# A change to a kernel

A Trainium2 kernel in Tile for eight cores. Each change is traced through the code before it is run; then its result is given, and at the end why.

## The inputs

From the reference program:

~~~python
kernel_name = 'mk_xattn_ffn_d2_seqx_r4_c03969'
~~~

The reference program's inputs, by name, type and shape, before any split over the cores:

~~~text
x: bfloat16 [64, 128, 256]
ctx_1024: bfloat16 [64, 128, 256]
L0_xattn_igate_w: bfloat16 [4, 768]
L0_xattn_igate_b: bfloat16 [4]
L0_xattn_fgate_w: bfloat16 [4, 768]
L0_xattn_fgate_b: bfloat16 [4]
L0_xattn_out_w: bfloat16 [256]
L0_ffn_weight: bfloat16 [256, 256]
L1_xattn_Wq: bfloat16 [256, 256]
L1_xattn_Wkv: bfloat16 [256, 512]
L1_ffn_w_gate: bfloat16 [1024, 256]
L1_ffn_w_up: bfloat16 [1024, 256]
L1_ffn_w_down: bfloat16 [256, 1024]
~~~

## The kernel

This version passes the check below.

~~~python
import itertools
from functools import partial as later
from concourse import mybir
from concourse.libnrt import get_dma_mask_from_physical, logical_to_physical_core_id
A = mybir.AluOpType
F = mybir.ActivationFunctionType
X = mybir.AxisListType
ET = mybir.EngineType
BF = mybir.dt.bfloat16
F32 = mybir.dt.float32
F16 = mybir.dt.float16
NB = 8
S = 128
E = 256
NH = 4
DH = 64
INNER = 1024
LN_EPS = 1e-5
NEG = -1.0e30
R16 = 1536.0
POOL = 100
ORDER = (
    14, 0, 0, 14, 15, 13, 0, 13, 14, 1, 0, 1, 0, 14, 1, 16, 1, 14, 0, 16, 0, 1, 3, 116,
    0, 3, 100, 0, 16, 1, 3, 1, 0, 0, 2, 3, 101, 2, 0, 0, 3, 1, 16, 2, 2, 1, 0, 12,
    1, 1, 12, 15, 0, 1, 2, 1, 0, 15, 3, 1, 2, 3, 15, 0, 2, 103, 1, 3, 0, 3, 1, 1,
    2, 102, 2, 0, 3, 1, 2, 2, 1, 1, 3, 1, 15, 2, 15, 16, 3, 1, 2, 3, 16, 2, 0, 0,
    15, 1, 3, 15, 2, 1, 3, 1, 2, 1, 2, 3, 15, 3, 1, 2, 2, 1, 3, 0, 1, 1, 2, 2,
    3, 1, 0, 16, 16, 3, 1, 3, 2, 0, 1, 3, 2, 0, 1, 0, 16, 3, 116, 1, 1, 16, 0, 2,
    0, 1, 0, 0, 1, 2, 0, 3, 1, 2, 0, 101, 2, 1, 2, 101, 1, 2, 2, 101, 0, 2, 2, 3,
    3, 1, 0, 1, 101, 0, 0, 3, 2, 3, 0, 101, 1, 0, 3, 2, 1, 3, 101, 2, 2, 0, 3, 6,
    0, 100, 3, 100, 3, 0, 100, 2, 6, 6, 2, 0, 3, 2, 0, 7, 102, 102, 100, 2, 2, 7, 6, 100,
    3, 0, 7, 102, 3, 3, 6, 0, 3, 100, 4, 6, 2, 3, 6, 2, 3, 7, 103, 4, 103, 102, 4, 5,
    6, 3, 103, 2, 4, 6, 2, 5, 102, 6, 3, 5, 7, 102, 6, 9, 4, 6, 3, 5, 9, 103, 9, 6,
    103, 4, 7, 5, 4, 103, 3, 9, 8, 3, 4, 10, 5, 6, 5, 9, 4, 10, 10, 5, 9, 7, 9, 4,
    5, 7, 11, 5, 10, 11, 11, 9, 10, 5, 4, 5, 11, 9, 7, 4, 5, 9, 10, 11, 7, 4, 10, 5,
    10, 9, 7, 4, 9, 10, 11, 8, 11, 8, 11, 9, 10, 8, 7, 10, 11, 9, 10, 7, 8, 11, 10, 8,
    7, 8, 8, 11, 10, 8, 11, 8, 8, 11, 8, 8, 11, 8,
)
BANKS = (
    7, 0, 2, 6, 4, 6, 3, 2, 0, 6, 2, 0, 4, 0, 3, 6, 0, 2, 6, 4, 0, 7, 6, 4, 7, 3, 6, 0, 2, 6, 5, 4,
    2, 3, 1, 2, 4, 5, 3, 4, 5, 7, 6, 7, 5, 4, 0, 5, 2, 4, 6, 0, 5, 4, 2, 4, 6, 1, 0, 2, 1, 4, 6, 1,
    0, 2, 4, 0, 6, 1, 4, 0, 7, 6, 5, 4, 7, 6, 7, 5, 4, 0, 7, 6, 5, 4, 7, 6, 5, 7, 6, 7,
)
NT = 0
PW = 4
QF = 1e-5 / 127.0
R8 = 192.0
def input_shard_spec():
    shard = (("core_a", "core_b", "hbm"), None, None)
    rows = (("core_a", "core_b", "hbm"), None)
    return {"x": shard, "ctx_1024": shard, "L1_ffn_w_gate": rows, "L1_ffn_w_up": rows,
            "L1_ffn_w_down": (None, ("core_a", "core_b", "hbm"))}
def _phys(arm, rank):
    base = arm.logical - arm.logical % 8
    return logical_to_physical_core_id(base + rank, arm.node_id_4, trn_type="TRN2")
def _mask(arm, src, dst):
    return get_dma_mask_from_physical(_phys(arm, src), _phys(arm, dst))
def kernel(tc, ins, outs):
    nc = tc.nc
    V, AC, PL, PE, SP = nc.vector, nc.scalar, nc.gpsimd, nc.tensor, nc.sync
    with tc.sbuf_pool(name="sb", bufs=1) as sb, tc.psum_pool(name="ps", bufs=1) as pp:
        def T(name, shape, dt=BF):
            return sb.tile(shape, dt, name=name)
        def R(tag, shape, dt=BF, bufs=2):
            return sb.tile(shape, dt, name=tag, tag=tag, bufs=bufs)
        wide, narrow = itertools.cycle((0, 2, 4)), itertools.cycle((6, 7))
        place = []
        def bank(n):
            if place:
                return place.pop()
            return next(wide if n == 2 else narrow)
        def ptile(shape, dt, name, n):
            return pp.tile(shape, dt, name=name, offset=2048 * bank(n))
        def mm2(name="mm2", dt=F32):
            return ptile([128, 2, 512], dt, name, 2)
        def tp(name="tp", dt=BF):
            return ptile([128, 4, 128], dt, name, 1)
        def sm(shape, name="sm", dt=F32):
            return ptile(shape, dt, name, 1)
        x = T("x", [128, NB, E])
        c = T("c", [128, NB, E])
        xr = ins["x"].rearrange("b s e -> s b e")
        cr = ins["ctx_1024"].rearrange("b s e -> s b e")
        AC.dma_start(out=c[:, 0:4], in_=cr[:, 0:4])
        SP.dma_start(out=x[:, 0:4], in_=xr[:, 0:4])
        AC.dma_start(out=c[:, 4:8], in_=cr[:, 4:8])
        SP.dma_start(out=x[:, 4:8], in_=xr[:, 4:8])
        AC.preload_act_table_set("natural_log_exp_and_others")
        gw = T("gw", [8, 3 * E])
        SP.dma_start(out=gw[0:4], in_=ins["L0_xattn_igate_w"][:, :])
        SP.dma_start(out=gw[4:8], in_=ins["L0_xattn_fgate_w"][:, :])
        gb = T("gb", [1, 2, NH])
        for j, nm in enumerate(("L0_xattn_igate_b", "L0_xattn_fgate_b")):
            SP.dma_start(out=gb[:, j], in_=ins[nm][:].rearrange("(o h) -> o h", o=1))
        wf = T("wf", [128, 2, E])
        SP.dma_start(out=wf[:], in_=ins["L0_ffn_weight"].rearrange("(k p) i -> p k i", p=128))
        wl = T("wl", [128, 3, 2, 128])
        SP.dma_start(out=wl[:, 0].rearrange("p k i -> p (k i)"), in_=ins["L1_ffn_w_gate"][:, :])
        SP.dma_start(out=wl[:, 1].rearrange("p k i -> p (k i)"), in_=ins["L1_ffn_w_up"][:, :])
        SP.dma_start(out=wl[:, 2], in_=ins["L1_ffn_w_down"].rearrange("(k p) i -> p k i", p=128))
        wq = T("wq", [128, 2, E])
        SP.dma_start(out=wq[:], in_=ins["L1_xattn_Wq"].rearrange("(k p) i -> p k i", p=128))
        wkv = T("wkv", [128, 2, 2 * E])
        SP.dma_start(out=wkv[:], in_=ins["L1_xattn_Wkv"].rearrange("(k p) i -> p k i", p=128))
        wo = T("wo", [128, E])
        SP.dma_start(out=wo[:], in_=ins["L0_xattn_out_w"][:].rearrange("(o e) -> o e", o=1).broadcast_to([128, E]))
        idb = T("idb", [128, 128])
        PL.memset(idb[:], 0.0)
        PL.affine_select(idb[:], idb[:], pattern=[[-1, 128]], compare_op=A.not_equal,
                         fill=1.0, base=0, channel_multiplier=1)
        id32 = T("id32", [128, 128], F32)
        idh = T("idh", [128, 128], F16)
        V.tensor_copy(idh[:], idb[:])
        cm = T("cm", [128, 128])
        V.memset(cm[:], 0.0)
        PL.affine_select(cm[:], cm[:], pattern=[[1, 128]], compare_op=A.is_ge,
                         fill=NEG, base=0, channel_multiplier=-1)
        ind = T("ind", [128, 32])
        V.memset(ind[64:128], 0.0)
        indm = T("indm", [128, 32])
        cen = T("cen", [128, 128])
        V.memset(cen[:], 0.0)
        V.memset(cen[0:64, 0:64], -1.0 / DH)
        V.memset(cen[64:128, 64:128], -1.0 / DH)
        ones32 = T("ones32", [128, 128], F32)
        PL.memset(ones32[:], 1.0)
        oneb = T("oneb", [128, 128])
        PL.memset(oneb[:], 1.0)
        va = T("va", [128, NB, NH, DH + 1])
        PL.memset(va[:, :, :, DH:DH + 1], 1.0)
        wfa = T("wfa", [128, 2, E])
        kTa = T("kTa", [128, 2, NB, S])
        vv = T("vv", [128, NB, E])
        def rsqrt(dst, src, scale, bias):
            AC.activation(dst, src, F.Ln, scale=scale, bias=bias)
            return AC.activation(dst, dst, F.Exp, scale=-0.5)
        def transpose_in(src, ident):
            t = tp(dt=src.dtype)
            for k in range(2):
                for b in range(2):
                    PE.transpose(t[:, k * 2 + b], src[:, b, k * 128:(k + 1) * 128], ident[:])
            return t[:].rearrange("p (k b) s -> p k b s", k=2)
        def a_copy(dst, src):
            AC.activation(dst, src, F.Copy)
        q = T("q", [128, NB, E])
        qT = T("qT", [128, 2, NB, S])
        cT = T("cT", [128, 2, NB, S])
        e8 = T("e8", [128, 32], F32)
        asp = T("asp", [128, 128])
        PL.memset(asp[64:128], 0.0)
        msp = T("msp", [128, 128])
        PL.memset(msp[64:128], 0.0)
        wsc = T("wsc", [128, 4], F32)
        wiv = T("wiv", [128, 4], F32)
        wsn = T("wsn", [128, 4], F32)
        asum = T("asum", [128, 4], F32)
        alls = T("alls", [128, 8, 4], F32)
        mine = T("mine", [128, 3 * E])
        allw = T("allw", [128, 8, 3 * E])
        w1 = T("w1", [128, E])
        mhalf = T("mhalf", [128, 2], F32)
        PL.memset(mhalf[:], -0.5)
        half = T("half", [128, 2], F32)
        PL.memset(half[:], 0.5)
        exps, lns = [], []
        pend = [[] for _ in range(17)]
        def powr(dst, src, scale):
            PL.tensor_scalar(dst, src, scale, LN_EPS, A.mult, A.add)
            PL.tensor_tensor(dst, dst, mhalf[:], A.pow)
        x1 = T("x1", [128, NB, E])
        x2 = T("x2", [128, NB, E])
        x3 = T("x3", [128, NB, E], F32)
        xqT = T("xqT", [128, 2, NB, S])
        sgx = T("sgx", [128, NB], F32)
        sux = T("sux", [128, NB], F32)
        wqT = T("wqT", [128, 2, 2, 128])
        wkT = T("wkT", [128, 2, 2, 128])
        def prologue():
            V.tensor_copy(id32[:], idb[:])
            V.tensor_copy(ind[0:32], idb[0:32, 0:32])
            V.tensor_copy(ind[32:64], idb[32:64, 32:64])
            V.tensor_tensor(cen[:], cen[:], idb[:], A.add)
            V.tensor_scalar(indm[:], ind[:], -1.0, None, A.mult)
            mvs, rss = [], []
            for g in range(2):
                st = T(f"st{g}", [128, 4, 6], F32)
                mv = T(f"mv{g}", [128, 4, 2], F32)
                rs = T(f"rs{g}", [128, 4], F32)
                for i in range(4):
                    V.bn_stats(st[:, i], x[:, 4 * g + i])
                for i in range(4):
                    V.bn_aggr(mv[:, i], st[:, i])
                if g == 1:
                    rsqrt(rss[0][:], mvs[0][:, :, 1], 1.0, LN_EPS)
                for h in range(2):
                    sl = slice(4 * g + 2 * h, 4 * g + 2 * h + 2)
                    a_copy(cT[:, :, sl], transpose_in(c[:, sl], idb))
                mvs.append(mv)
                rss.append(rs)
            rsqrt(rss[1][:], mvs[1][:, :, 1], 1.0, LN_EPS)
            gt = sm([128, 6, 8], "gt", BF)
            for k in range(6):
                PE.transpose(gt[:, k], gw[:, k * 128:(k + 1) * 128], idb[0:8, 0:8])
            gts = T("gts", [128, 6, 8], F32)
            gwt = T("gwt", [128, 4, 8])
            a_copy(gts[:], gt[:])
            gps_ = mm2("gps")
            gps = gps_[:, 0, 0:64].rearrange("p (j b h) -> p j b h", j=2, b=NB)
            for j in range(2):
                PE.matmul(gps[:, j], lhsT=oneb[0:1], rhs=gb[:, j].unsqueeze(1).broadcast_to([1, NB, NH]),
                          start=(j == 0), stop=False, skip_group_check=True)
            def gate_part(ks, bs):
                for k in ks:
                    for b in bs:
                        src = cT[:, k - 2, b] if k >= 2 else qT[:, k, b]
                        PE.matmul(gps[:, :, b], lhsT=src, rhs=gwt[:, k].rearrange("p (j h) -> p j h", j=2),
                                  start=False, stop=(b == NB - 1 and k == 1), skip_group_check=True)
            for b in range(NB):
                V.tensor_scalar(q[:, b], x[:, b], mvs[b // 4][:, b % 4, 0:1], rss[b // 4][:, b % 4:b % 4 + 1],
                                A.subtract, A.mult)
                if b == 3:
                    V.tensor_copy(gwt[:, 0:2], gts[:, 0:2])
                    V.tensor_tensor(gwt[:, 2:4], gts[:, 2:4], gts[:, 4:6], A.add)
            for pr in range(4):
                sl = slice(2 * pr, 2 * pr + 2)
                tq = tp() if pr % 2 else ptile([128, 4, 512], BF, "tq", 2)[:, :, 0:128]
                for k in range(2):
                    for i in range(2):
                        PE.transpose(tq[:, 2 * k + i], q[:, 2 * pr + i, k * 128:(k + 1) * 128], idb[:])
                (a_copy if pr < 2 else V.tensor_copy)(qT[:, :, sl], tq[:].rearrange("p (k b) s -> p k b s", k=2) if pr % 2 else tq.rearrange("p (k b) s -> p k b s", k=2))
                if pr == 1:
                    gate_part((2, 3), range(NB))
            gate_part((0, 1), range(NB))
            jk = T("jk", [128, 512])
            for j, f in enumerate((wf[:].rearrange("p a b -> p (a b)"),) + tuple(
                    wl[:, k].rearrange("p a b -> p (a b)") for k in range(3))):
                AC.activation(jk[:, 0:f.shape[1]], f, F.Abs, accum_out=asum[:, j:j + 1])
            gsb = T("gsb", [128, 64], F32)
            V.tensor_copy(gsb[:], gps_[:, 0, 0:64])
            gp = mm2("gp")[0:64, 0, 0:128]
            PE.transpose(gp, gsb[:], id32[:])
            fab = T("fab", [32, 128], F32)
            AC.activation(fab[:], gp[32:64], F.Abs)
            AC.activation(fab[:], fab[:], F.Exp, scale=-1.0)
            AC.activation(fab[:], fab[:], F.Ln, bias=1.0)
            fmn = T("fmn", [32, 128], F32)
            V.tensor_scalar(fmn[:], gp[32:64], 0.0, None, A.min)
            V.tensor_copy(wqT[:], transpose_in(wq[:], idb))
            V.tensor_copy(wkT[:], transpose_in(wkv[:, :, 0:E], idb))
            for _ in centred_values(0):
                pass
            cs = T("cs", [32, 129], F32)
            V.memset(cs[:, 0:1], 0.0)
            V.tensor_tensor_scan(cs[:, 1:129], fmn[:], fab[:], 0.0, A.add, A.subtract)
            al = T("al", [32, 128], F32)
            V.tensor_tensor(al[:], gp[0:32], cs[:, 0:128], A.subtract)
            mx = T("mx", [32, 128], F32)
            V.tensor_tensor_scan(mx[:], al[:], al[:], -3.0e38, A.max, A.max)
            a_copy(asp[0:32], al[:])
            kv = keys_values()
            next(kv)
            V.tensor_tensor(asp[32:64], al[:], asp[0:32], A.subtract)
            V.tensor_copy(msp[0:32], mx[:])
            V.tensor_tensor(msp[32:64], mx[:], msp[0:32], A.subtract)
            en = T("en", [32, 128], F32)
            V.tensor_tensor(en[:], cs[:, 1:129], mx[:], A.add)
            V.tensor_scalar(en[:], en[:], -1.0, 25.0, A.mult, A.min)
            AC.activation(en[:], en[:], F.Exp)
            return en, kv
        def thresholds(en):
            ent = sm([128, 32], "ent")
            PE.transpose(ent[:], en[:], id32[0:32, 0:32])
            yield
            AC.activation(e8[:], ent[:], F.Copy, scale=8.0, bias=8.0e-8)
        def centred_values(h):
            vp = mm2("vc")
            vv4 = vp[:].rearrange("p i (b j d) -> p (i b) j d", b=2, j=2)
            for b in range(4):
                for j in range(2):
                    PE.matmul(vv4[:, b, j], lhsT=cT[:, j, 4 * h + b], rhs=cen[:], start=True, stop=True)
            yield
            a_copy(va[:, 4 * h:4 * h + 4, :, 0:DH], vp[:].rearrange("p i (b h d) -> p (i b) h d", b=2, h=NH))
        def ternary(f, j):
            V.tensor_scalar(f, f, wiv[:, j:j + 1], R8, A.mult, A.add)
            V.tensor_scalar(f, f, R8 + 1.0, R8 - 1.0, A.min, A.max)
        def linear0_weights():
            tot = sm([128, 1], "tot")
            PE.matmul(tot[:], lhsT=ones32[:], rhs=asum[:, 0:1], start=True, stop=True)
            yield
            V.tensor_scalar(wsc[:, 0:1], tot[:], 1.0 / (E * E), 1e-5, A.mult, A.max)
            V.reciprocal(wiv[:, 0:1], wsc[:, 0:1])
            ternary(wf[:].rearrange("p a b -> p (a b)"), 0)
            yield
            wfm = T("wfm", [128, 2], F32)
            V.tensor_reduce(wfm[:], wf[:], axis=X.X, op=A.add)
            V.tensor_scalar(wfm[:], wfm[:], 1.0 / E, None, A.mult)
            for k in range(2):
                V.tensor_scalar(wf[:, k], wf[:, k], wfm[:, k:k + 1], wsc[:, 0:1], A.subtract, A.mult)
            yield
            t = transpose_in(wf[:], idb)
            yield
            V.tensor_copy(wfa[:].rearrange("p k (a o) -> p k a o", a=2), t)
        def mlp_weights(cc):
            cc.wait_inc(cc.sems[0], 16, acquire=[alls[:]])
            tot = sm([128, 8, 4], "tot2")
            PE.matmul(tot[:].rearrange("p r j -> p (r j)"), lhsT=ones32[:],
                      rhs=alls[:].rearrange("p r j -> p (r j)"), start=True, stop=True)
            yield
            wts_ = T("wts_", [128, 3], F32)
            V.tensor_reduce(wts_[:], tot[:, :, 1:4].rearrange("p r j -> p j r"), axis=X.X, op=A.add)
            V.tensor_scalar(wsc[:, 1:4], wts_[:], 1.0 / (E * INNER), 1e-5, A.mult, A.max)
            V.reciprocal(wiv[:, 1:4], wsc[:, 1:4])
            pend[16].append([later(PL.tensor_scalar, wsn[:, 1:3], wsc[:, 1:3], QF, 1.0, A.mult, A.mult),
                             later(PL.tensor_scalar, wsn[:, 3:4], wsc[:, 3:4], 1.0 / 127.0, 1.0, A.mult, A.mult)])
            yield
            for k in range(3):
                ternary(wl[:, k].rearrange("p a b -> p (a b)"), k + 1)
            yield
            for k in range(3):
                t = tp()
                for i in range(2):
                    PE.transpose(t[:, i], wl[:, k, i], idb[:])
                yield
                V.tensor_scalar(mine[:, k * E:(k + 1) * E], t[:, 0:2].rearrange("p a b -> p (a b)"), -R8, None, A.add)
                if k == 2:
                    pend[16].append([later(cc.remote_dma_broadcast_einops, allw[:], mine[:], remote_sem=cc.sems[1],
                                           repeat="R p f -> S p R f")])
                yield
            cc.wait_inc(cc.sems[1], 16, acquire=[allw[:]])
        def keys_values():
            gq = mm2("gq")
            g32 = T("g32", [128, 2, E], F32)
            gsum = T("gsum", [128, 2], F32)
            gT = T("gT", [128, 2, E])
            for j in range(2):
                for k in range(2):
                    PE.matmul(gq[:, j, 0:E], lhsT=wkT[:, k, j], rhs=wqT[:, k].rearrange("p a b -> p (a b)"),
                              start=(k == 0), stop=(k == 1))
                AC.activation(g32[:, j], gq[:, j, 0:E], F.Copy, scale=1.0 / 16.0, accum_out=gsum[:, j:j + 1])
            yield
            V.tensor_scalar(gsum[:], gsum[:], -1.0 / E, None, A.mult)
            for j in range(2):
                V.tensor_scalar(gT[:, j], g32[:, j], gsum[:, j:j + 1], None, A.add)
            yield
            for h in range(2):
                vp = mm2("vp")
                vpv = vp[:].rearrange("p i (b e) -> p (i b) e", b=2)
                for i in range(4):
                    for j in range(2):
                        PE.matmul(vpv[:, i], lhsT=cT[:, j, 4 * h + i], rhs=wkv[:, j, E:2 * E],
                                  start=(j == 0), stop=(j == 1))
                yield
                a_copy(vv[:, 4 * h:4 * h + 4], vpv)
                yield
            for i in range(2):
                kp = mm2("kp")
                for hf in range(2):
                    for j in range(2):
                        PE.matmul(kp[:, hf], lhsT=gT[:, j, i * 128:(i + 1) * 128],
                                  rhs=cT[:, j, 4 * hf:4 * hf + 4].rearrange("p b s -> p (b s)"),
                                  start=(j == 0), stop=(j == 1))
                yield
                a_copy(kTa[:, i], kp[:].rearrange("p a (b s) -> p (a b) s", b=4))
                yield
        def sequence_pair(pr):
            bs = (2 * pr, 2 * pr + 1)
            sl = slice(2 * pr, 2 * pr + 2)
            def W(tag, shape, dt=BF):
                return R(tag, shape, dt, bufs=3 if tag in ("r_de", "r_cc", "r_xc") else 4)
            qk = mm2("qk")
            for r in range(2):
                for i, b in enumerate(bs):
                    for j in range(2):
                        PE.matmul(qk[:, r, i * 256 + j * 128:i * 256 + (j + 1) * 128],
                                  lhsT=cT[64 * r:64 * r + 64, j, b], rhs=qT[64 * r:64 * r + 64, j, b],
                                  start=True, stop=True)
            yield
            dd = mm2("dd")
            for i in range(2):
                for r in range(2):
                    PE.matmul(dd[:, r, i * 256:(i + 1) * 256].rearrange("p (j s) -> p j s", j=2), lhsT=idb[:],
                              rhs=cm[:].unsqueeze(1).broadcast_to([128, 2, 128]),
                              start=(i == 0), stop=False, skip_group_check=True)
            for m in range(2):
                if m == 1:
                    yield
                for i, b in enumerate(bs):
                    for j in range(2):
                        for r in range(2):
                            row = 4 * b + 2 * j + r
                            o1 = dd[:, r, i * 256 + j * 128:i * 256 + (j + 1) * 128]
                            if m == 0:
                                PE.matmul(o1, lhsT=asp[:], rhs=ind[:, row:row + 1].broadcast_to([128, 128]),
                                          start=False, stop=False, skip_group_check=True)
                            else:
                                PE.matmul(o1, lhsT=indm[:, row:row + 1].broadcast_to([128, 128]), rhs=msp[:],
                                          start=False, stop=(i == 1 and j == 1), skip_group_check=True)
            yield
            de = W("r_de", [128, 2, 512])
            cc_ = W("r_cc", [128, 2, 512])
            AC.activation(de[:], dd[:], F.Exp)
            yield
            V.tensor_tensor(cc_[:], qk[:], de[:], A.mult)
            yield
            hc = W("r_hc", [128, 2, NH, DH])
            sq = W("r_sq", [128, 2, NH, DH])
            sa = W("r_sa", [128, 2, NH], F32)
            hv = mm2("hp")
            hv4 = hv[:, :, 0:NH * (DH + 1)].rearrange("p i (h d) -> p i h d", h=NH)
            for i, b in enumerate(bs):
                for h in range(NH):
                    j, r = h // 2, h % 2
                    PE.matmul(hv4[:, i, h], lhsT=cc_[:, r, i * 256 + j * 128:i * 256 + (j + 1) * 128],
                              rhs=va[:, b, h], start=True, stop=True)
            yield
            a_copy(hc[:], hv4[:, :, :, 0:DH])
            AC.activation(sa[:], hv4[:, :, :, DH], F.Abs)
            hw = W("r_hw", [128, 2, E])
            pend[pr].append([later(PL.tensor_tensor, hw[:], hc[:].rearrange("p b h d -> p b (h d)"),
                                   w1[:].unsqueeze(1).broadcast_to([128, 2, E]), A.mult)])
            yield
            AC.activation(sq[:], hc[:], F.Square)
            yield
            ss = W("r_ss", [128, 8], F32)
            nn = W("r_nn", [128, 8], F32)
            V.scalar_tensor_tensor(nn[:], sa[:].rearrange("p b h -> p (b h)"), 8.0e-8, e8[:, 8 * pr:8 * pr + 8], A.add, A.max)
            yield
            V.scalar_tensor_tensor(nn[:], nn[:], LN_EPS * DH, nn[:], A.mult, A.mult)
            yield
            V.tensor_reduce(ss[:], sq[:].rearrange("p b h d -> p (b h) d"), axis=X.X, op=A.add)
            yield
            V.tensor_tensor(nn[:], ss[:], nn[:], A.add)
            yield
            hs = W("r_hs", [128, 2, NH], F32)
            lns.append(rsqrt(hs[:].rearrange("p b h -> p (b h)"), nn[:], 1.0 / DH, 0.0))
            yield
            t1 = W("r_t1", [128, 2, E])
            V.tensor_tensor(t1[:].rearrange("p b (h d) -> p b h d", h=NH),
                            hw[:].rearrange("p b (h d) -> p b h d", h=NH),
                            hs[:].unsqueeze(3).broadcast_to([128, 2, NH, DH]), A.mult)
            yield
            V.tensor_tensor(x1[:, sl], t1[:], x[:, sl], A.add)
            yield
            t = transpose_in(x1[:, sl], idb)
            yield
            st = W("r_st1", [128, 2, 6], F32)
            mv = W("r_mv1", [128, 2, 2], F32)
            for i in range(2):
                V.bn_stats(st[:, i], x1[:, 2 * pr + i])
            yield
            for i in range(2):
                V.bn_aggr(mv[:, i], st[:, i])
            yield
            xT = W("r_x1T", [128, 2, 2, S])
            a_copy(xT[:], t)
            yield
            r = W("r_r1", [128, 2], F32)
            lns.append(rsqrt(r[:], mv[:, :, 1], 1.0, LN_EPS))
            yield
            fo = sm([128, 2, E], "fo")
            for i in range(2):
                for k in range(2):
                    PE.matmul(fo[:, i], lhsT=xT[:, k, i], rhs=wfa[:, k], start=(k == 0), stop=(k == 1))
            yield
            s2 = W("r_s2", [128, 2], F32)
            for i in range(2):
                V.scalar_tensor_tensor(x2[:, 2 * pr + i], fo[:, i], r[:, i:i + 1], x1[:, 2 * pr + i], A.mult, A.add,
                                       accum_out=s2[:, i:i + 1])
            yield
            t = transpose_in(x2[:, sl], idb)
            yield
            xT = W("r_x2T", [128, 2, 2, S])
            a_copy(xT[:], t)
            yield
            q2 = W("r_q2", [128, 2], F32)
            for i in range(2):
                jk = R("r_jk2", [128, E], bufs=1)
                AC.activation(jk[:], x2[:, 2 * pr + i], F.Square, accum_out=q2[:, i:i + 1])
            yield
            m = W("r_m2_", [128, 2], F32)
            z = W("r_z2", [128, 2], F32)
            V.scalar_tensor_tensor(m[:], s2[:], 1.0 / (E * E), s2[:], A.mult, A.mult)
            yield
            V.scalar_tensor_tensor(z[:], q2[:], 1.0 / E, m[:], A.mult, A.subtract)
            yield
            V.tensor_scalar(z[:], z[:], 0.0, None, A.max)
            r = W("r_r2", [128, 2], F32)
            if pr < PW:
                yield
                lns.append(rsqrt(r[:], z[:], 1.0, LN_EPS))
            else:
                pend[pr].append([later(powr, r[:], z[:], 1.0)])
            yield
            sc = sm([128, 2, S], "sc")
            for i in range(2):
                for k in range(2):
                    PE.matmul(sc[:, i], lhsT=xT[:, k, i], rhs=kTa[:, k, 2 * pr + i], start=(k == 0), stop=(k == 1))
            yield
            nm = W("r_nm", [128, 2], F32)
            V.tensor_reduce(nm[:], sc[:], axis=X.X, op=A.max, negate=True)
            yield
            V.tensor_tensor(nm[:], nm[:], r[:], A.mult)
            yield
            pe_ = W("r_pe", [128, 2, S])
            ps = W("r_ps", [128, 2], F32)
            for i in range(2):
                last = AC.activation(pe_[:, i], sc[:, i], F.Exp, scale=r[:, i:i + 1], bias=nm[:, i:i + 1],
                                     accum_out=ps[:, i:i + 1])
            exps.append(last)
            yield
            pt = tp()
            for i in range(2):
                PE.transpose(pt[:, i], pe_[:, i], idb[:])
            yield
            pT = W("r_pT1", [128, 2, S])
            a_copy(pT[:], pt[:, 0:2])
            yield
            rc = W("r_rc", [128, 2], F32)
            V.reciprocal(rc[:], ps[:])
            yield
            av = sm([128, 2, E], "av")
            for i in range(2):
                PE.matmul(av[:, i], lhsT=pT[:, i], rhs=vv[:, 2 * pr + i], start=True, stop=True)
            yield
            sm3 = W("r_sm3", [128, 2], F32)
            for i in range(2):
                b = 2 * pr + i
                V.scalar_tensor_tensor(x3[:, b], av[:, i], rc[:, i:i + 1], x2[:, b], A.mult, A.add,
                                       accum_out=sm3[:, i:i + 1])
            yield
            V.tensor_scalar(sm3[:], sm3[:], -1.0 / E, None, A.mult)
            xc = W("r_xc", [128, 2, E], F32)
            for i in range(2):
                pend[pr].append([later(PL.tensor_scalar, xc[:, i], x3[:, 2 * pr + i], 1.0, sm3[:, i:i + 1],
                                       A.mult, A.add)])
            yield
            sq3 = W("r_sq3", [128, 2], F32)
            for i in range(2):
                jk = R("r_jk3", [128, E], bufs=1)
                AC.activation(jk[:], x3[:, 2 * pr + i], F.Square, bias=sm3[:, i:i + 1],
                              accum_out=sq3[:, i:i + 1])
            sd = W("r_sd", [128, 2], F32)
            pend[pr].append([
                later(PL.tensor_scalar, sq3[:], sq3[:], QF * QF / E, QF * QF * LN_EPS, A.mult, A.add),
                later(PL.tensor_tensor, sd[:], sq3[:], half[:], A.pow)])
            yield
            am = W("r_am", [128, 2], F32)
            V.tensor_reduce(am[:], xc[:], axis=X.X, op=A.max, apply_absolute_value=True)
            yield
            V.scalar_tensor_tensor(am[:], am[:], 1.0 / 127.0, sd[:], A.mult, A.max)
            yield
            qs = W("r_qs", [128, 2], F32)
            V.reciprocal(qs[:], am[:])
            xq = W("r_xq", [128, 2, E], F16)
            pend[pr].append([later(PL.tensor_scalar, xq[:, i], xc[:, i], qs[:, i:i + 1], R16, A.mult, A.add)
                             for i in range(2)])
            r3 = W("r_r3", [128, 2], F32)
            pend[pr].append([later(PL.tensor_tensor, r3[:], sq3[:], mhalf[:], A.pow),
                             later(PL.tensor_tensor, r3[:], r3[:], am[:], A.mult)])
            half_g = 0.5 if 2 * pr < NT else 1.0
            pend[pr].append([
                later(PL.tensor_scalar, sgx[:, sl], r3[:], wsn[:, 1:2], half_g, A.mult, A.mult),
                later(PL.tensor_scalar, sux[:, sl], r3[:], wsn[:, 2:3], half_g, A.mult, A.mult)])
            yield
            t = transpose_in(xq[:], idh)
            yield
            AC.activation(xqT[:, :, sl], t, F.Copy, bias=-R16)
        ys = {}
        def mlp(b):
            gu = []
            for w in (0, E):
                dst = mm2("gu")
                gu.append(dst)
                for n in range(2):
                    for k in range(2):
                        PE.matmul(dst[:, n].rearrange("p (r o) -> p r o", r=4), lhsT=xqT[:, k, b],
                                  rhs=allw[:, 4 * n:4 * n + 4, w + k * 128:w + (k + 1) * 128],
                                  start=(k == 0), stop=(k == 1))
                yield
            gg, uu = gu
            sg = R("r_sg", [128, INNER], bufs=3)
            gf = gg[:].rearrange("p a b -> p (a b)")
            if b < NT:
                act = AC.activation(sg[:], gf, F.Tanh, scale=sgx[:, b:b + 1])
                before = lns
            else:
                act = AC.activation(sg[:], gf, F.Silu, scale=sgx[:, b:b + 1])
                before = exps
            for e in before:
                tc.add_manual_dep(act.ins, e.ins.name, mybir.DependencyInfo(
                    mybir.DependencyClass.NoSync, mybir.DependencyReason.DATA), reason="table sets in turn")
            yield
            if b < NT:
                V.scalar_tensor_tensor(sg[:], sg[:], 1.0, gf, A.add, A.mult)
                yield
            p = R("r_p", [128, INNER], bufs=4)
            m1 = R("r_m1", [128, 1], F32, bufs=8)
            V.tensor_tensor_reduce(p[:], sg[:], uu[:].rearrange("p a b -> p (a b)"), sux[:, b:b + 1], 1e-5,
                                   A.mult, A.max, accum_out=m1[:])
            yield
            jn = R("r_jn", [128, INNER], bufs=1)
            m2 = R("r_m2", [128, 1], F32, bufs=8)
            qs = R("r_qp", [128, 1], F32, bufs=8)
            V.tensor_scalar(jn[:], p[:], -1.0, m1[:], A.mult, A.max, accum_out=m2[:])
            yield
            yc = R("r_yc", [128, 1], F32, bufs=8)
            m3 = R("r_m3", [128, 1], F32, bufs=8)
            V.tensor_scalar(m3[:], m2[:], 1.0 / 127.0, None, A.mult)
            yield
            V.reciprocal(qs[:], m3[:])
            yield
            pq = R("r_pq", [128, INNER], F16, bufs=3)
            V.tensor_scalar(pq[:], p[:], qs[:], R16, A.mult, A.add)
            V.tensor_scalar(yc[:], m2[:], wsn[:, 3:4], None, A.mult)
            yield
            pT = R("r_pT", [128, 8, 128], bufs=3)
            for h in range(2):
                t = tp(dt=F16)
                for k in range(4):
                    PE.transpose(t[:, k], pq[:, (4 * h + k) * 128:(4 * h + k + 1) * 128], idh[:])
                yield
                AC.activation(pT[:, 4 * h:4 * h + 4], t[:], F.Copy, bias=-R16)
                yield
            yp = sm([128, E], "yp")
            for k in range(8):
                PE.matmul(yp[:], lhsT=pT[:, k], rhs=allw[:, k, 2 * E:3 * E], start=(k == 0), stop=(k == 7))
            yield
            y = T(f"y{b}", [128, E])
            V.scalar_tensor_tensor(y[:], yp[:], yc[:], x3[:, b], A.mult, A.add)
            ys[b] = y
        with tc.manual_schedule(engines={ET.DVE, ET.Activation, ET.PE, ET.Pool}):
            en, kv = prologue()
            PL.tensor_scalar(w1[:], wo[:], 1.0, None, A.add)
            with tc.collective(replica_groups=[list(range(8))], shared_outs=[alls[:], allw[:]], sems=2) as cc:
                cc.remote_dma_broadcast_einops(alls[:], asum[:], remote_sem=cc.sems[0], repeat="R p f -> S p R f")
                parts = ([sequence_pair(p) for p in range(4)] + [mlp(b) for b in range(NB)]
                         + [centred_values(1), thresholds(en), linear0_weights(), kv, mlp_weights(cc)])
                place.extend(reversed(BANKS))
                for n in ORDER:
                    if n < POOL:
                        next(parts[n], None)
                    else:
                        for call in pend[n - POOL].pop(0):
                            call()
        gat = T("gat", [128, 8, NB, E])
        ov = outs[0].rearrange("(c b) s e -> s c b e", c=8)
        with tc.collective(replica_groups=[list(range(8))], shared_outs=[gat[:]], sems=NB) as cc:
            for arm in tc.SwitchCoreId([ET.Pool, ET.SP], n=256):
                r = arm.logical % 8
                if r == 0:
                    cc.wait_entry_barrier(synchronizes=[gat[:]])
                    n = sum(bin(_mask(arm, i, 0)).count("1") for i in range(1, 8))
                    for b in ys:
                        cc.wait_inc(cc.sems[b], n, acquire=[gat[:, :, b]])
                        SP.dma_start(out=ov[:, 0, b], in_=ys[b][:])
                        SP.dma_start(out=ov[:, 1:8, b], in_=gat[:, 1:8, b])
                else:
                    for b in ys:
                        cc.remote_dma(gat[:, r, b], ys[b][:], remote_sem=cc.sems[b],
                                      pid=_phys(arm, 0) % 8, routing_id=arm.pa.rid,
                                      dma_engine_mask=_mask(arm, r, 0))
~~~

## The check

Each version is built for the chip and then run in the instruction-level simulator with its race detector on. The run must end, and the outputs must be finite and agree with the reference within bounds. A version can fail by a data race, a semaphore race, a deadlock, NaN or inf, wrong values, a read of memory that it has not written, or a refusal by the build. The simulator fills memory that was never written with NaN and refuses most reads of bytes that still belong to an earlier tile. Tile gives a tile its slot at its first write; tiles of one tag take their slots in the order in which the code first writes them, while other ready work may be reordered; a deadlock over slots is found when the kernel is built.

## Change 1, to the kernel above

~~~diff
--- before.py
+++ after.py
@@ -20,29 +20,29 @@
 R16 = 1536.0
 POOL = 100
 ORDER = (
-    14, 0, 0, 14, 15, 13, 0, 13, 14, 1, 0, 1, 0, 14, 1, 16, 1, 14, 0, 16, 0, 1, 3, 116,
-    0, 3, 100, 0, 16, 1, 3, 1, 0, 0, 2, 3, 101, 2, 0, 0, 3, 1, 16, 2, 2, 1, 0, 12,
-    1, 1, 12, 15, 0, 1, 2, 1, 0, 15, 3, 1, 2, 3, 15, 0, 2, 103, 1, 3, 0, 3, 1, 1,
-    2, 102, 2, 0, 3, 1, 2, 2, 1, 1, 3, 1, 15, 2, 15, 16, 3, 1, 2, 3, 16, 2, 0, 0,
-    15, 1, 3, 15, 2, 1, 3, 1, 2, 1, 2, 3, 15, 3, 1, 2, 2, 1, 3, 0, 1, 1, 2, 2,
-    3, 1, 0, 16, 16, 3, 1, 3, 2, 0, 1, 3, 2, 0, 1, 0, 16, 3, 116, 1, 1, 16, 0, 2,
-    0, 1, 0, 0, 1, 2, 0, 3, 1, 2, 0, 101, 2, 1, 2, 101, 1, 2, 2, 101, 0, 2, 2, 3,
-    3, 1, 0, 1, 101, 0, 0, 3, 2, 3, 0, 101, 1, 0, 3, 2, 1, 3, 101, 2, 2, 0, 3, 6,
-    0, 100, 3, 100, 3, 0, 100, 2, 6, 6, 2, 0, 3, 2, 0, 7, 102, 102, 100, 2, 2, 7, 6, 100,
-    3, 0, 7, 102, 3, 3, 6, 0, 3, 100, 4, 6, 2, 3, 6, 2, 3, 7, 103, 4, 103, 102, 4, 5,
-    6, 3, 103, 2, 4, 6, 2, 5, 102, 6, 3, 5, 7, 102, 6, 9, 4, 6, 3, 5, 9, 103, 9, 6,
-    103, 4, 7, 5, 4, 103, 3, 9, 8, 3, 4, 10, 5, 6, 5, 9, 4, 10, 10, 5, 9, 7, 9, 4,
-    5, 7, 11, 5, 10, 11, 11, 9, 10, 5, 4, 5, 11, 9, 7, 4, 5, 9, 10, 11, 7, 4, 10, 5,
-    10, 9, 7, 4, 9, 10, 11, 8, 11, 8, 11, 9, 10, 8, 7, 10, 11, 9, 10, 7, 8, 11, 10, 8,
-    7, 8, 8, 11, 10, 8, 11, 8, 8, 11, 8, 8, 11, 8,
+    0, 0, 15, 14, 0, 14, 1, 0, 14, 1, 13, 1, 0, 13, 14, 1, 16, 14, 0, 16, 12, 0, 1, 116,
+    2, 12, 100, 2, 16, 0, 1, 2, 0, 1, 0, 0, 3, 2, 101, 3, 0, 0, 2, 1, 15, 0, 3, 15,
+    1, 2, 0, 1, 1, 3, 0, 16, 0, 2, 15, 1, 3, 1, 102, 2, 15, 15, 0, 1, 2, 0, 16, 3,
+    1, 16, 0, 2, 0, 2, 3, 1, 1, 15, 103, 15, 0, 3, 1, 1, 3, 0, 2, 16, 16, 3, 3, 0,
+    0, 0, 16, 3, 116, 16, 1, 1, 0, 2, 0, 0, 1, 3, 15, 3, 1, 2, 1, 0, 1, 1, 0, 2,
+    0, 3, 2, 0, 1, 2, 3, 1, 0, 3, 1, 1, 0, 0, 2, 2, 0, 3, 1, 2, 2, 0, 3, 3,
+    3, 1, 2, 1, 0, 3, 2, 0, 100, 1, 100, 3, 2, 0, 100, 2, 2, 0, 3, 0, 2, 100, 2, 1,
+    1, 2, 2, 1, 3, 3, 2, 100, 0, 1, 0, 100, 3, 2, 1, 3, 3, 2, 103, 5, 3, 1, 101, 3,
+    101, 3, 101, 2, 1, 5, 2, 2, 5, 1, 1, 3, 101, 2, 4, 2, 101, 2, 1, 3, 3, 5, 4, 102,
+    1, 102, 2, 3, 101, 2, 6, 4, 102, 5, 3, 6, 6, 2, 5, 3, 2, 5, 4, 103, 3, 7, 103, 102,
+    7, 3, 7, 103, 6, 2, 2, 102, 3, 4, 9, 102, 6, 9, 3, 4, 9, 6, 7, 103, 8, 103, 6, 9,
+    3, 103, 8, 8, 6, 9, 3, 6, 6, 6, 4, 8, 11, 6, 11, 9, 4, 11, 9, 8, 6, 11, 4, 10,
+    4, 9, 11, 9, 4, 8, 6, 9, 9, 11, 10, 8, 7, 4, 9, 11, 8, 4, 10, 11, 7, 5, 11, 9,
+    7, 4, 11, 7, 10, 11, 8, 11, 7, 5, 8, 8, 9, 11, 7, 10, 8, 7, 10, 5, 11, 8, 7, 10,
+    10, 7, 8, 5, 7, 10, 5, 10, 10, 5, 10, 10, 5, 10,
 )
 BANKS = (
-    7, 0, 2, 6, 4, 6, 3, 2, 0, 6, 2, 0, 4, 0, 3, 6, 0, 2, 6, 4, 0, 7, 6, 4, 7, 3, 6, 0, 2, 6, 5, 4,
-    2, 3, 1, 2, 4, 5, 3, 4, 5, 7, 6, 7, 5, 4, 0, 5, 2, 4, 6, 0, 5, 4, 2, 4, 6, 1, 0, 2, 1, 4, 6, 1,
-    0, 2, 4, 0, 6, 1, 4, 0, 7, 6, 5, 4, 7, 6, 7, 5, 4, 0, 7, 6, 5, 4, 7, 6, 5, 7, 6, 7,
+    0, 2, 7, 4, 6, 3, 2, 3, 0, 6, 2, 0, 4, 6, 4, 0, 2, 1, 0, 4, 2, 6, 0, 5, 4, 6, 1, 5, 5, 4, 5, 4,
+    7, 6, 5, 3, 6, 7, 4, 6, 5, 7, 6, 5, 6, 0, 7, 2, 7, 6, 4, 6, 0, 7, 2, 4, 6, 2, 1, 0, 4, 6, 3, 0,
+    2, 7, 4, 2, 7, 6, 0, 6, 5, 4, 2, 5, 4, 7, 6, 5, 4, 1, 0, 6, 7, 0, 1, 0, 7, 6, 5, 4,
 )
 NT = 0
-PW = 4
+PW = 3
 QF = 1e-5 / 127.0
 R8 = 192.0
 def input_shard_spec():
~~~

### Trace

1. Hunk by hunk. `ORDER` is replaced: it alters the trace order of the generators in `parts` (0-3 pairs, 4-11 `mlp`, 12 `centred_values`, 13 `thresholds`, 14 `linear0_weights`, 15 `kv`, 16 `mlp_weights`) and of the `pend` pops (100-103, 116). `BANKS` is replaced: it alters the banks of PSUM tiles made in the loop. `PW` goes from 4 to 3: pair 3 takes the branch `pend[pr].append([later(powr, r[:], z[:], 1.0)])`. No shape, SBUF pool tag or `bufs` count changes.

2. Do the lists have the right lengths? Each pair makes 3 wide and 7 one-bank tiles, so 40. Each `mlp` makes 2 `gu`, 2 `tp` and 1 `yp`, so 40 for eight. `vc`, `ent`, 2 in part 14, 4 left in `kv` and 4 in part 16 add 12. The total is 92, and the new `BANKS` has 32+32+28 = 92. The lengths agree.

3. What does `PW = 3` do to pair 3? The `yield` before `rsqrt` vanishes, so pair 3 has 44 steps and pairs 0-2 have 45. `pend[3]` gets eight entries: hw, powr, xc, xc, sq3/sd, xq, r3, sgx/sux. In row 8, `3, 3, 2, 103, 5, 3, 1, 101, 3` runs 3:28 (queues powr), 3:29 (`sc`), pops powr, then 3:30 (`nm`) and 3:31, `V.tensor_tensor(nm[:], nm[:], r[:], A.mult)`. So `r` is written before it is read. `powr` works on SBUF tiles only, as a Pool instruction must.

4. Are the early banks free when taken? Pair 0 `qk` takes 0-1 and `dd` 2-3; `tot` takes 7 and is read at 14:2; pair 1 `dd` takes 6-7 after that. `ent` takes 3 after 0:4 has read `dd`. `hp` of pair 0 takes 0-1 after 0:5 has read `qk`; `vc` takes 6-7 after 1:4. Pair 2 `qk` takes 2-3 after 14:5 and 16:2. All previous readers are already traced.

5. A middle stretch, rows 3-5: t of 0:16 takes bank 1, `tp` of 16:4 bank 0, `vp` of 15:5 4-5 after 3:4 read `dd`, `kp` 2-3 after 2:7, `hp` of pair 3 6-7 after 3:5, the second `kp` 6-7 after 3:7. `fo` of pair 0 takes 5 after 15:6, and `tp` of 16:8 takes 5 after 0:22. Each closes on a copy or read traced earlier.

6. Are the pops early for any entry, or the inputs unwritten? Row 1's 116 follows 16:2, and row 5's 116 follows 16:9, with 16:10 (`cc.wait_inc(cc.sems[1], ...)`) after it. `wfa` is written at 14:5 before 0:21, and `kTa` completes at 15:10 before 0:30. `pend[0]` is popped seven times in rows 2, 7 and 8, each after its append: 0:39 before the two xc pops, 0:43 before the xq pop, and sgx is out in row 8, before 5:3 reads it in row 9.

7. The `mlp` banks from row 8: 5:1 takes 0-1, 5:2 takes 2-3, 4:1 takes 4-5, 4:2 takes 0-1 after 5:3, 6:1 takes 2-3 after 5:4, 6:2 takes 4-5 after 4:3, 7:1 takes 6-7 after 1:45 and 3:37, 7:2 takes 2-3 after 6:3, 9:1 takes 0-1 after 4:4 and 2:45, 9:2 takes 4-5 after 6:4. The banks stay sound through row 11.

8. SBUF slots with few buffers. `r_de` and `r_cc` have 3: 3:4 follows 0:5 and 3:5 follows 0:6, so the first pair's tiles are done with. `r_xc` has 3: pair 3's first xc pop (row 10) follows pair 0's xq pop (row 7). `r_sg` has 3: first writes run 5, 4, 6, 7, 9; 7:3 follows 5:4 and 9:3 follows 4:4. These have room.

9. `r_p` has `bufs=4`. It is first written at step 4, `V.tensor_tensor_reduce(p[:], sg[:], ...)`, and last read at step 8, `V.tensor_scalar(pq[:], p[:], qs[:], R16, A.mult, A.add)`. Both are Vector instructions. Are five `p` tiles ever live?

10. Count the steps. Part 5: one entry in row 8 (5:1), three in row 9 (5:2-5:4), three in row 10 (5:5-5:7), none in row 11. Part 4: two in row 9, two in row 10 (4:4 last), two in row 11 (4:5, 4:6). Part 6: three in row 10, four in row 11 (6:4-6:7). Part 7: one in row 10, three in row 11 (7:4 last). Part 9: four in row 11, `9, 102, 6, 9, 3, 4, 9, 6, 7, 103, 8, 103, 6, 9`, so 9:4 is the row's last entry.

11. So `p` is first written by 5:4, 4:4, 6:4 and 7:4, which fill all four slots, and then by 9:4. At that point part 5 stands at step 7, part 4 at step 6, part 6 at step 7 and part 7 at step 4. None has reached step 8. The nearest one, 6:8, is the first 6 of row 12; 5:8 comes only in row 14 (`7, 5, 11, 9`).

12. Can another slot or a reorder rescue 9:4? All four holders still owe a read, so it does not matter whether slots rotate or any free one serves. The loop stands inside `tc.manual_schedule(engines={ET.DVE, ...})`, so Vector work is issued in traced order. So 6:8 cannot pass 9:4. 9:4 needs a slot that only a later Vector instruction frees: a cycle.

13. Did the old order avoid this? It started with part 6, and its 6:8 opens row 12, ahead of any fifth `p`. `bufs=4` sufficed there, so the count agrees with the passing code.

14. Remaining places: in row 11 `r_pq` and `r_pT` are not yet begun, and `r_jn` with one buffer is reused only after each step 5, its sole access. Nothing fails before 9:4.

15. Weighing: the new order asks for five live `r_p` tiles with four slots, and the fifth write precedes on its own engine every read that would release one. This is certain on every schedule and is met when the slots are assigned at build. The `PW` change and the banks traced hold. The forecast is a deadlock over slots.

Verdict before the run: it deadlocks (chance of passing: 4 in 100).

### Result

The version deadlocked.

~~~text
concourse.bass_interp.DeadlockException: Deadlock detected!
Tile r_p_1223 (needed by I-1225, InstCustomDveAnt from kernel.py::598) is waiting for a slot of tag 'r_p' (without tag= or offset=, a tile's tag is its name) of pool 'sb' (bufs=4); all of that tag's slots are held by r_p_1079, r_p_1137, r_p_1166, r_p_1210.
If the tiles on a line above must be live at the same time, raise bufs= for their tag or give some of them another tag.
Core 0, ins I-1241, InstTensorScalarPtr from kernel.py::613 deadlocked waiting for instruction I-1225, InstCustomDveAnt from kernel.py::598 to start in instruction I-1241
Core 0, ins I-1242, InstTensorScalarPtr from kernel.py::614 deadlocked waiting for instruction I-1241, InstTensorScalarPtr from kernel.py::613 to start in instruction I-1242
Core 0, ins I-1246, InstTensorScalarPtr from kernel.py::604 deadlocked waiting for instruction I-1225, InstCustomDveAnt from kernel.py::598 to complete in instruction I-1246
Core 0, ins I-1246, InstTensorScalarPtr from kernel.py::604 deadlocked waiting for instruction I-1242, InstTensorScalarPtr from kernel.py::614 to start in instruction I-1246
Core 0, ins I-1250, InstMatmult from kernel.py::620 deadlocked waiting for instruction I-1241, InstTensorScalarPtr from kernel.py::613 to complete in instruction I-1250
Core 0, ins I-1251, InstMatmult from kernel.py::620 deadlocked waiting for instruction I-1241, InstTensorScalarPtr from kernel.py::613 to complete in instruction I-1251
Core 0, ins I-1251, InstMatmult from kernel.py::620 deadlocked waiting for instruction I-1250, InstMatmult from kernel.py::620 to start in instruction I-1251
Core 0, ins I-1252, InstMatmult from kernel.py::620 deadlocked waiting for instruction I-1251, InstMatmult from kernel.py::620 to start in instruction I-1252
Core 0, ins I-1252, InstMatmult from kernels/tile_own_f06
~~~

## Trying a fix

Steps 10 to 12 found it. `r_p_1223`, needed by I-1225, is `9:4`; `r_p_1079`, `r_p_1137`, `r_p_1166` and `r_p_1210` belong to parts 5, 4, 6 and 7. I-1241, likely `6:8`, queues behind it. Late `5:8` in `ORDER` is the fault. The message is cut.

~~~diff
--- before.py
+++ after.py
@@ -31,8 +31,8 @@
     101, 3, 101, 2, 1, 5, 2, 2, 5, 1, 1, 3, 101, 2, 4, 2, 101, 2, 1, 3, 3, 5, 4, 102,
     1, 102, 2, 3, 101, 2, 6, 4, 102, 5, 3, 6, 6, 2, 5, 3, 2, 5, 4, 103, 3, 7, 103, 102,
-    7, 3, 7, 103, 6, 2, 2, 102, 3, 4, 9, 102, 6, 9, 3, 4, 9, 6, 7, 103, 8, 103, 6, 9,
+    7, 3, 7, 103, 6, 2, 2, 102, 3, 4, 9, 102, 6, 9, 3, 4, 9, 6, 7, 103, 8, 103, 6, 5, 9,
     3, 103, 8, 8, 6, 9, 3, 6, 6, 6, 4, 8, 11, 6, 11, 9, 4, 11, 9, 8, 6, 11, 4, 10,
-    4, 9, 11, 9, 4, 8, 6, 9, 9, 11, 10, 8, 7, 4, 9, 11, 8, 4, 10, 11, 7, 5, 11, 9,
-    7, 4, 11, 7, 10, 11, 8, 11, 7, 5, 8, 8, 9, 11, 7, 10, 8, 7, 10, 5, 11, 8, 7, 10,
+    4, 9, 11, 9, 4, 8, 6, 9, 9, 11, 10, 8, 7, 4, 9, 11, 8, 4, 10, 11, 7, 11, 9,
+    7, 4, 11, 11, 7, 10, 8, 11, 7, 5, 8, 8, 9, 11, 7, 10, 8, 7, 10, 5, 11, 8, 7, 10,
     10, 7, 8, 5, 7, 10, 5, 10, 10, 5, 10, 10, 5, 10,
 )
~~~

With 5:8 ahead of 9:4, the live `r_p` sets at 9:4, 8:4 and 11:4 are four each. `r_pq` now holds part 5 for long, but 11:11 ahead of 7:8 keeps it at three; `r_pT` also peaks at three. The moved entries change no bank assignment, the later banks recount as free, and SBUF does not grow. The remaining risk is a race or wrong values that the deadlock hid. Chance of passing: 88 in 100.

The patched version passed the check.

The run confirms that 5:8 ahead of 9:4 removes the cycle while `BANKS`, `PW = 3` and `bufs=4` stay. It ran in the simulator and not on a chip. The patch cures the fault. It gives up the place of 5:8 in the drawn order, and part 5 now holds an `r_pq` tile until 5:11. Putting 11:11 before 7:8 was not tested alone, so its need is not proven.

## Why change 1 failed

At any moment of the schedule a tag may have no more live tiles than `bufs`, counted from first write to last access; a first write beyond that waits. Under `manual_schedule`, a first write must not wait for a slot whose release is a later instruction of its own engine or waits, through other engines, for one. Here both ends are Vector instructions, `mlp` steps 4 and 8. The first passing kernel was protected by its `ORDER` alone: 6:8 precedes 9:4, its fifth write.

The trace in hindsight. The forecast of a deadlock was right, and steps 9 to 12 decided it.

Step 11 is false in "5:8 comes only in row 14": the quoted `7, 5, 11, 9` ends row 13. Step 13 is false in "its 6:8 opens row 12": in the old `ORDER`, 6:8 opens row 11. Neither slip changes the finding, since 6:8 still follows 9:4 in the failing order and precedes it in the old one.

The deadlocked run could not test the bank and `PW` arguments of steps 3 to 8 for races or wrong values. The patched version keeps `BANKS` and `PW = 3` and passed, so no second fault was hidden there that the check could find.

To carry over. When a change permutes the traced order under `manual_schedule`, list for each tag the first writes and last accesses in that order. Check that no first write needs a slot whose release comes later on the same engine, or depends through other engines on an instruction that does.
